# A change to a kernel

A Trainium2 kernel in raw Bass. Each change is traced through the code before it is run; then its result is given, and at the end why.

## The inputs

The reference program's inputs, by name, type and shape:

~~~text
x: float32 [3125, 256]
src: int32 [50000]
dst: int32 [50000]
edge_attr_128: float32 [50000, 128]
edge_attr_16: float32 [50000, 16]
edge_attr_64: float32 [50000, 64]
edge_weight1: float32 [50000, 1]
L0_gnn_W_in2f: float32 [256, 256]
L0_gnn_Wf1: float32 [64, 256]
L0_gnn_bf1: float32 [256]
L0_gnn_Wf2: float32 [256, 256]
L0_gnn_bf2: float32 [256]
L0_gnn_Wo1: float32 [256, 256]
L0_gnn_bo1: float32 [256]
L0_gnn_Wo2: float32 [256, 256]
L0_gnn_bo2: float32 [256]
L0_ffn_router_w: float32 [8, 256]
L0_ffn_w1: float32 [8, 256, 256]
L0_ffn_b1: float32 [8, 256]
L0_ffn_w2: float32 [8, 256, 256]
L0_ffn_b2: float32 [8, 256]
L1_gnn_W_l: float32 [256, 256]
L1_gnn_b_l: float32 [256]
L1_gnn_W_r: float32 [256, 256]
L1_gnn_b_r: float32 [256]
L1_gnn_W_e: float32 [16, 256]
L1_gnn_att: float32 [4, 64]
L1_gnn_W_res: float32 [256, 256]
L1_gnn_bias: float32 [256]
L1_ffn_Wg: float32 [256, 8]
L1_ffn_bg: float32 [8]
L1_ffn_W1: float32 [8, 256, 1024]
L1_ffn_b1: float32 [8, 1024]
L1_ffn_W2: float32 [8, 1024, 256]
L1_ffn_b2: float32 [8, 256]
L2_gnn_W1: float32 [256, 128]
L2_gnn_b1: float32 [128]
L2_gnn_W2: float32 [128, 64]
L2_gnn_b2: float32 [64]
L2_gnn_W3: float32 [64, 128]
L2_gnn_b3: float32 [128]
L2_gnn_W4: float32 [128, 256]
L2_gnn_b4: float32 [256]
L2_ffn_Wr: float32 [256, 8]
L2_ffn_br: float32 [8]
L2_ffn_W1: float32 [8, 256, 256]
L2_ffn_b1: float32 [8, 256]
L2_ffn_g1: float32 [8, 256]
L2_ffn_be1: float32 [8, 256]
L2_ffn_m1: float32 [8, 256]
L2_ffn_v1: float32 [8, 256]
L2_ffn_W2: float32 [8, 256, 256]
L2_ffn_b2: float32 [8, 256]
L2_ffn_g2: float32 [8, 256]
L2_ffn_be2: float32 [8, 256]
L2_ffn_m2: float32 [8, 256]
L2_ffn_v2: float32 [8, 256]
L2_ffn_Wo: float32 [8, 256, 256]
L2_ffn_bo: float32 [8, 256]
L3_gnn_Wn: float32 [256, 256]
L3_gnn_bn: float32 [256]
L3_gnn_We: float32 [256, 128]
L3_gnn_be: float32 [256]
L3_gnn_attn: float32 [1, 1, 256]
L3_ffn_gate_w: float32 [256, 8]
L3_ffn_gate_b: float32 [8]
L3_ffn_w1: float32 [8, 256, 1024]
L3_ffn_b1: float32 [8, 1024]
L3_ffn_w2: float32 [8, 1024, 256]
L3_ffn_b2: float32 [8, 256]
~~~

## The kernel

This version passes the check below. Parts that the changes do not touch are left out, as marked.

~~~python
from contextlib import ExitStack
import numpy as np
import concourse.bass as bass
from concourse import mybir
F32 = mybir.dt.float32
I32 = mybir.dt.int32
BF16 = mybir.dt.bfloat16
ALU = mybir.AluOpType
ACT = mybir.ActivationFunctionType
AX = mybir.AxisListType
P = 128
N = 3125
D = 256
DC = D // P
E = 50000
NT = -(-N // P)
NP = NT * P
TAIL = N - (NT - 1) * P
EC = E // P
EX = E - EC * P
PAIR = 2 * P
BATCH = 4
# ... lines 23 to 34 left out
UN = 5
NI = NT // UN
assert NT % UN == 0
def at(tensor, t, width):
    if isinstance(t, int):
        return tensor[:, t * width:(t + 1) * width]
    return tensor[:, bass.ds(t * width, width)]
# ... lines 42 to 49 left out
        self.number, self.far, self.near = at_column, at_column + 1, at_column + 2
# ... lines 51 to 55 left out
        self.keep = s.sb(f"keep_{key}", [P, PAIRS])
class Chain:
    def __init__(self, eng, sem, base=0):
        self.eng, self.sem, self.base, self.n = eng, sem, base, 0
# ... lines 60 to 73 left out
    def sb(self, name, shape, dt=F32):
        return self.ctx.enter_context(self.nc.sbuf_tensor(f"{self.name}_{name}", shape, dt))
    def ps(self, name, shape, dtype=F32):
        return self.ctx.enter_context(self.nc.psum_tensor(f"{self.name}_{name}", shape, dtype))
    def sem(self, name):
        self.sems.append(self.nc.alloc_semaphore(f"{self.name}_{name}"))
        return self.sems[-1]
class Net:
# ... lines 82 to 87 left out
        self.before = s.sb("before", [P, P])
# ... lines 89 to 91 left out
        self.columns = s.sb("columns", [P, P])
# ... lines 93 to 95 left out
        self.work = s.sb("work", [P, NT * 260])
# ... lines 97 to 106 left out
    def table(self, width):
        if width not in self.tables:
            self.tables[width] = self.nc.dram_tensor(f"table{width}", [NP, width], F32, kind="Internal").ap()
# ... lines 110 to 112 left out
def column(vector):
    return vector.rearrange("(p o) -> p o", o=1)
# ... lines 115 to 118 left out
def tiled(ap, width):
    return ap.rearrange("p (t d) -> p t d", d=width)
# ... lines 121 to 124 left out
class Front:
# ... lines 126 to 132 left out
        self.ps = s.ps("turn", [P, 2, 512])
# ... lines 134 to 171 left out
    def take(self, dve, q, k, fill):
        dve.wait_ge(self.turned, q + 1)
        fill(at(self.xn, k, D)).then_inc(self.normed, 1)
    def turn(self, pe, net, q, k, width=D, tick=None):
        pe.wait_ge(self.normed, q + 1)
        pe.wait_ge(self.xT_ready, bank_free(q, k))
        if tick is not None:
            pe.sem_inc(tick, 1)
        for lo in range(0, width, P):
            n = min(P, width - lo)
            ins = pe.transpose(self.ps[0:n, k % 2, lo:lo + P], self.xn[:, k * D + lo:k * D + lo + n], net.ident[:, :])
        ins.then_inc(self.turned, 1)
    def keep(self, act, q, k, rows=P, chunks=DC):
        act.wait_ge(self.turned, UN + q + 1)
        act.wait_ge(self.projected, q + 1)
        act.activation(self.xT[0:rows, k * D:k * D + chunks * P], self.ps[0:rows, k % 2, 0:chunks * P], ACT.Copy).then_inc(self.xT_ready, 1)
# ... lines 188 to 234 left out
class Numbering:
    def __init__(self, s, shared, to, near, far, weight):
        self.to, self.near, self.far, self.weight = to, near, far, weight
# ... lines 238 to 245 left out
    def shared(s):
        wide, one = [P, EC + 1], [P, NT]
# ... lines 248 to 263 left out
    def vector(self, dve, net):
        to, near, far = self.to, self.near, self.far
# ... lines 266 to 319 left out
        for lo, hi, p in ((0, EC, P), (EC, EC + 1, EX)):
# ... lines 321 to 333 left out
class Scatter:
    def __init__(self, s, net, to, columns, ring, chunks, first=0, last=True):
        self.to, self.a, self.columns, self.ring, self.chunks = to, net.a, columns, ring, chunks
        assert first % columns == 0
        self.ahead = first // columns
        self.rec = [s.sb(f"rec_{to.key}{b}", [P, columns * to.width]) for b in range(ring)]
# ... lines 340 to 349 left out
    def load(self, sp, q, i, b):
        if not isinstance(i, int) or i:
            sp.wait_ge(self.scattered[b], i * 16 * self.columns)
        rec = tiled(self.rec[b][:, :], self.to.width)
# ... lines 354 to 370 left out
    def load_left(self, sp):
        for b in range(self.ring):
            sp.wait_ge(self.scattered[b], self.chunks // self.ring * 16 * self.columns)
        for n, (j, w_j, p) in enumerate(self.left):
            rec = tiled(self.rec[n][0:p, 0:w_j * self.to.width], self.to.width)
# ... lines 376 to 409 left out
def l0_gnn_nodes(net):
# ... lines 411 to 416 left out
    with ExitStack() as ctx:
# ... lines 418 to 439 left out
        def _(sp):
# ... lines 441 to 446 left out
            for to in (net.by_src, net.by_dst):
                sp.dma_start(to.records.rearrange("(p n t) r -> p n (t r)", p=P, t=BLANKS),
                             blank[to.key][:, :].unsqueeze(1).to_broadcast([P, ST // BLANKS, BLANKS * to.width])).then_inc(to.blanked, 16)
# ... lines 450 to 468 left out
        def _(dve):
            for to in (net.by_src, net.by_dst):
                dve.memset(blank[to.key][:, :], 0.0).then_inc(blank_step, 1)
            for n, to in enumerate((net.by_src, net.by_dst)):
                dve.wait_ge(blank_step, n + 1)
                dve.memset(tiled(blank[to.key][:, :], to.width)[:, :, to.near:to.near + 1], -1.0).then_inc(blank_step, 1)
# ... lines 475 to 487 left out
        def _(pe):
# ... lines 489 to 491 left out
            with pe.Fori(0, NI) as i:
                for k in range(UN):
                    t = i * UN + k
                    f.turn(pe, net, t, k)
# ... lines 496 to 500 left out
        def _(act):
# ... lines 502 to 504 left out
            for i in range(NI):
                if i >= 2:
                    act.wait_ge(h_stored[i % 2], 16 * (i // 2))
                for k in range(UN):
                    t = i * UN + k
                    f.keep(act, t, k)
                    act.wait_ge(f.projected, UN + t + 1)
                    act.activation(at(h, i % 2 * UN + k, D), ps[:, k % 2, 0:D], ACT.Copy).then_inc(h_ready, 1)
                act.wait_ge(h_ready, UN + (i + 1) * UN)
                act.dma_start(node_rows(table, i * UN, UN), tiled(at(h, i % 2, UN * D), D)).then_inc(h_stored[i % 2], 16)
            act.wait_ge(h_stored[0], 48)
# ... lines 516 to 521 stand in the diff
        self.rec = [s.sb(f"rec{b}", [P, BATCH * self.n]) for b in range(RING)]
        self.idx = [s.sb(f"idx{b}", [P, BATCH], I32) for b in range(RING)]
        self.rows = [s.sb(f"rows{b}", [P, BATCH * width]) for b in range(RING)]
        self.onehot = [s.sb(f"onehot{b}", [P, BATCH * P]) for b in range(RING)]
        self.rec_loaded = [s.sem(f"rec_loaded{b}") for b in range(RING)]
        self.hot_ready = s.sem("hot_ready")
# ... lines 528 to 531 left out
        self.pool_tick = s.sem("pool_tick")
        self.pe_tick = s.sem("pe_tick")
    def load_batch(self, sp, q, b):
        sp.wait_ge(self.rec_free, q + 1)
        sp.dma_start(tiled(self.rec[b][:, :], self.n), batch_records(self.placed.records, q, self.lo, self.placed.width))\
# ... lines 537 to 543 left out
    def gather_batch(self, pool, q, b):
        pool.wait_ge(self.hot_ready, q + 1)
        pool.wait_ge(self.rows_free, q + 1)
        pool.sem_inc(self.pool_tick, 1)
        for k in range(BATCH):
            pool.indirect_dma_start(at(self.rows[b], k, self.width), None, self.table,
                                    bass.IndirectOffsetOnAxis(self.idx[b][:, k:k + 1], 0)).then_inc(self.rows_loaded[b], 16)
    def gather(self, pool):
        with pool.Fori(0, NB // RING) as i:
            for b in range(RING):
                self.gather_batch(pool, i * RING + b, b)
    def column(self, b, c, k=None):
        c -= self.lo
        if k is None:
            return tiled(self.rec[b][:, :], self.n)[:, :, c]
        return self.rec[b][:, k * self.n + c:k * self.n + c + 1]
    def columns(self, b, k, c, w):
        c -= self.lo
        return self.rec[b][:, k * self.n + c:k * self.n + c + w]
    def hot(self, eng, q, i, b, tick=None):
        eng.wait_ge(self.rec_loaded[b], i * 16 + 16)
# ... lines 565 to 575 stand in the diff
    deepest = max(lag for lag, _ in stages)
    assert deepest <= ring and total % ring == 0
    def alone(t):
        for lag, step in stages:
            q = t - lag
            if 0 <= q < total:
                step(q, q // ring, q % ring)
    for t in range(ring):
        alone(t)
    with eng.Fori(0, total // ring - 1) as j:
        for u in range(ring):
            for lag, step in stages:
                b = (u - lag) % ring
                i = j + 1 if u >= lag else j
                step(i * ring + b, i, b)
    for t in range(total, total + deepest):
        alone(t)
def block_of(eng, placed, pair):
    return eng.value_load(placed.block_row[0:1, bass.ds(pair, 1)], min_val=0, max_val=NT - 1)
def open_sums(net, pe, ps, opens):
    width = ps.shape[1]
    for lo in range(0, width, 512):
        n = min(512, width - lo)
        ins = pe.matmul(ps[:, lo:lo + n], net.zeros[:, 0:P], net.zeros[:, 0:n], start=opens, stop=not opens)
    return ins
BESIDE = EC // NB * NB
def l0_gnn_edges(net):
    nc, a = net.nc, net.a
    HC = D // P
    WIDE = BATCH * P
    with ExitStack() as ctx:
# ... lines 607 to 614 left out
        half = s.sb("half", [P, 1])
        rbfT = [s.sb(f"rbfT{b}", [64, WIDE]) for b in range(RING)]
        raised = [s.sb(f"raised{c}", [P, WIDE]) for c in range(HC)]
        hidT = [s.sb(f"hidT{b}", [P, HC * WIDE]) for b in range(RING)]
        shifted = s.sb("shifted", [P, BATCH * D])
        msg = [s.sb(f"msg{b}", [P, BATCH * D]) for b in range(RING)]
        total = [s.sb(f"total{k}", [P, D]) for k in range(TWO)]
        ps_t = s.ps("ps_t", [64, WIDE])
        ps_h = s.ps("ps_h", [P, HC, 512])
# ... lines 624 to 630 left out
        raise_step = s.sem("raise_step")
        powered = s.sem("powered")
        logged = s.sem("logged")
        hid_ready = s.sem("hid_ready")
# ... lines 635 to 643 left out
        def _(sp):
            sp.dma_start(wf1[:, :], a["L0_gnn_Wf1"]).then_inc(loaded, 16)
            sp.dma_start(wf2[:, :].rearrange("p (c n) -> p c n", c=HC), chunked(a["L0_gnn_Wf2"])).then_inc(loaded, 16)
            for c in range(HC):
                sp.dma_start(bf1[:, c:c + 1], column(a["L0_gnn_bf1"][c * P:(c + 1) * P])).then_inc(loaded, 16)
# ... lines 649 to 664 left out
        def _(dve):
            dve.sem_inc(g.rec_free, RING)
            dve.sem_inc(g.rows_free, RING)
            dve.memset(net.work[:, 0:NT * D], 0.0).then_inc(cleared, 1)
            dve.memset(total[(PAIRS - 1) % TWO][:, :], 0.0).then_inc(cleared, 1)
            dve.memset(half[:, :], 0.5).then_inc(cleared, 1)
            dve.wait_ge(loaded, 80)
            dve.tensor_scalar(bf1_ln2[:, :], bf1[:, :], -LN2, None, ALU.add).then_inc(cleared, 1)
            dve.sem_inc(hid_ready, HC)
# ... lines 674 to 677 left out
            def clamp(q, i, b):
                for c in range(HC):
                    dve.wait_ge(hidden, HC * q + c + 1)
                    dve.tensor_scalar(raised[c][:, :], ps_h[:, c, :], bf1[:, c:c + 1], CLAMP, ALU.add, ALU.min)\
                        .then_inc(raise_step, 1)
            def hide(q, i, b):
                for c in range(HC):
                    dve.wait_ge(logged, HC * q + c + 1)
                    dve.scalar_tensor_tensor(at(hidT[b], c, WIDE), ps_h[:, c, :], bf1_ln2[:, c:c + 1], raised[c][:, :],
                                             ALU.add, ALU.max).then_inc(hid_ready, 1)
            def message(q, i, b):
                g.wait_rows(dve, i, b)
                for k in range(TWO):
# ... lines 691 to 693 left out
                    dve.tensor_tensor(tiled(at(shifted, k, 2 * D), D), tiled(ps_w[:, k, 0:2 * D], D),
                                      bf2[:, :].unsqueeze(1).to_broadcast([P, 2, D]), ALU.add).then_inc(shifted_ready, 1)
# ... lines 696 to 703 left out
            def add(q, i, b):
                for k in range(TWO):
                    n = q * TWO + k
                    dve.wait_ge(summed, n + 1)
                    dve.wait_ge(total_ready, n + TWO)
                    dve.wait_ge(flushed, n + 1)
                    dve.scalar_tensor_tensor(total[k][:, :], total[1 - k][:, :], g.placed.keep[:, bass.ds(n, 1)],
                                             ps_s[:, k, 0:D], ALU.mult, ALU.add).then_inc(total_ready, 1)
            skewed(dve, (1, clamp), (0, lambda q, i, b: g.hot(dve, q, i, b)), (2, message), (1, hide), (3, add))
        @block.tensor
        def _(pe):
            pe.sem_inc(g.hot_free, RING)
            pe.wait_ge(loaded, 80)
            def turn(q, i, b):
                pe.wait_ge(g.rec_loaded[b], i * 16 + 16)
                pe.wait_ge(rbf_ready, q + 1)
                pe.sem_inc(g.pe_tick, 1)
                for k in range(BATCH):
                    ins = pe.transpose(at(ps_t, k, P), g.columns(b, k, 0, 64), net.ident[:, :])
                ins.then_inc(turned, 1)
            def hide(q, i, b):
                pe.wait_ge(rbf_ready, q + 2)
                for c in range(HC):
                    pe.wait_ge(hid_ready, HC * q + c + 1)
                    pe.matmul(ps_h[:, c, :], wf1[:, c * P:(c + 1) * P], rbfT[b][:, :], start=True, stop=True)\
                        .then_inc(hidden, 1)
            def filter(q, i, b):
                pe.wait_ge(hid_ready, HC * q + 2 * HC)
# ... lines 732 to 740 left out
            def add(q, i, b):
                for k in range(TWO):
                    n = q * TWO + k
                    pe.wait_ge(msg_ready, n + TWO + 1)
                    pe.wait_ge(total_ready, n + 1)
                    for m in range(2):
                        ins = pe.matmul(ps_s[:, k, 0:D], at(g.onehot[b], 2 * k + m, P), at(msg[b], 2 * k + m, D),
                                        start=m == 0, stop=m == 1)
                    ins.then_inc(summed, 1)
                pe.wait_ge(summed, q * TWO + TWO)
                pe.sem_inc(g.hot_free, 1)
            skewed(pe, (1, hide), (2, filter), (0, turn), (3, add))
        @block.scalar
        def _(act):
# ... lines 755 to 757 left out
            def turn(q, i, b):
                act.wait_ge(turned, q + 1)
                act.activation(rbfT[b][:, :], ps_t[:, :], ACT.Copy).then_inc(rbf_ready, 1)
            def power(q, i, b):
                for c in range(HC):
                    act.wait_ge(raise_step, HC * q + c + 1)
                    act.activation(raised[c][:, :], raised[c][:, :], ACT.Exp).then_inc(powered, 1)
                for c in range(HC):
                    act.wait_ge(powered, HC * q + c + 1)
                    act.activation(raised[c][:, :], raised[c][:, :], ACT.Ln, bias=half[:, :], scale=0.5).then_inc(logged, 1)
            def flush(q, i, b):
                for k in range(TWO):
                    n = q * TWO + k
                    blk = block_of(act, g.placed, n)
# ... lines 772 to 774 left out
                    act.activation(at(net.work, blk, D), total[k][:, :], ACT.Copy).then_inc(flushed, 1)
            skewed(act, (1, power), (0, turn), (4, flush))
THIRD = (0, 1, 2, 0, 1)
def third_free(q):
    return UN + q - 1
def l0_gnn_update(net):
# ... lines 781 to 784 left out
    with ExitStack() as ctx:
        s = net.scope("l0u", ctx)
        f = Front(s)
        scatter = Scatter(s, net, net.by_dst, JC, DEEP, CHUNKS, first=BESIDE)
        wo1 = s.sb("wo1", [P, DC * D])
        wo2 = s.sb("wo2", [P, DC * D])
        bo1 = s.sb("bo1", [P, DC])
# ... lines 792 to 798 stand in the diff
        loaded = s.sem("loaded")
# ... lines 800 to 805 stand in the diff
        added = s.sem("added")
        block = ctx.enter_context(nc.Block())
        @block.sync
        def _(sp):
            for w, into in (("L0_gnn_Wo1", wo1), ("L0_gnn_Wo2", wo2)):
                sp.dma_start(into[:, :].rearrange("p (c n) -> p c n", c=DC), chunked(a[w])).then_inc(loaded, 16)
            for c in range(DC):
                sp.dma_start(bo1[:, c:c + 1], column(a["L0_gnn_bo1"][c * P:(c + 1) * P])).then_inc(loaded, 16)
# ... lines 814 to 822 left out
            scatter.scatter_left(pool)
        @block.vector
        def _(dve):
            link = Chain(dve, set_up)
# ... lines 827 to 833 stand in the diff
                dve.tensor_tensor(at(net.x, t, D), at(net.x, t, D), bo2[:, :], ALU.add).then_inc(biased, 1)
# ... lines 835 to 882 stand in the diff
    return pe.transpose(out, rows, net.ident[0:rows.shape[0], 0:rows.shape[0]])
def moe(net, name, router, bias, layers, last, last_bias):
    nc, a = net.nc, net.a
    with ExitStack() as ctx:
# ... lines 887 to 890 left out
        moe_front(net, name, logits, router, xT=xT)
        choose("all")(net, name, logits, bias, mix)
        moe_bias(net, name, mix, a[last_bias], net.x)
        moe_experts(net, name, xT, mix, net.x, layers, a[last])
def moe_front(net, name, logits, router, keeps_tokens=False, xT=None, xn=None):
    nc, a = net.nc, net.a
    by_expert = router.shape[0] == EXPERTS
    with ExitStack() as ctx:
# ... lines 899 to 909 left out
        pool_tick = s.sem("pool_tick")
# ... lines 911 to 920 left out
        def _(pool):
            pool.sem_inc(copied, UN)
            with pool.Fori(0, NI) as i:
                for k in range(UN):
                    t = i * UN + k
                    if xn is not None:
                        pool.wait_ge(f.normed, t + 1)
                        pool.sem_inc(pool_tick, 1)
# ... lines 929 to 931 left out
                    pool.sem_inc(pool_tick, 1)
# ... lines 933 to 936 left out
        def _(dve):
# ... lines 938 to 953 left out
            def keep(t, i, k):
                if keeps_tokens:
                    dve.wait_ge(f.normed, t + 1)
                    dve.tensor_tensor(at(net.x, t, D), at(net.x, t, D), at(f.xn, k, D), ALU.add).then_inc(kept, 1)
            def logit(t, i, k):
                dve.wait_ge(f.projected, UN + t + 1)
                dve.sem_inc(dve_tick, 1)
                dve.tensor_copy(at(logits, t, EXPERTS), ps[:, THIRD[k], 0:EXPERTS]).then_inc(logits_ready, 1)
            skewed(dve, (0, normalize), (1, keep), (3, logit), ring=UN, total=NT)
        @block.tensor
        def _(pe):
# ... lines 965 to 971 left out
            def project(t, i, k):
                pe.wait_ge(f.xT_ready, UN + t + 1)
                pe.wait_ge(logits_ready, third_free(t))
# ... lines 975 to 1003 left out
def choose(kind):
    def stage(net, name, logits, bias, mix):
        nc = net.nc
        with ExitStack() as ctx:
# ... lines 1008 to 1018 left out
            total = s.sb("total", [P, NT])
# ... lines 1020 to 1024 left out
            powered = s.sem("powered")
# ... lines 1026 to 1046 left out
            def _(act):
                power = {"probs": probs, "pair": total, "all": probs, "capacity": probs}[kind]
# ... lines 1049 to 1160 left out
def moe_bias(net, name, mix, bias, acc):
    nc = net.nc
    with ExitStack() as ctx:
# ... lines 1164 to 1182 left out
        def _(dve):
            dve.sem_inc(added, UN)
            def take(t, i, b):
# ... lines 1186 to 1188 left out
            def add(t, i, b):
                dve.wait_ge(biases, UN + t + 1)
                dve.tensor_tensor(at(acc, t, D), at(acc, t, D), ps[:, THIRD[b], 0:D], ALU.add).then_inc(added, 1)
            skewed(dve, (0, take), (3, add), ring=UN, total=NT)
        @block.tensor
        def _(pe):
# ... lines 1195 to 1197 left out
            def turn(t, i, b):
                pe.wait_ge(taken, t + 1)
                pe.wait_ge(kept, third_free(t))
                pe.sem_inc(tick, 1)
                pe.transpose(ps_t[:, THIRD[b], 0:P], own[b][:, :], net.ident[:, :]).then_inc(turned, 1)
# ... lines 1203 to 1208 left out
        def _(act):
            act.sem_inc(kept, UN)
            def keep(t, i, b):
                act.wait_ge(turned, UN + t + 1)
                act.wait_ge(biases, t + 1)
                act.activation(ownT[b][:, :], ps_t[:, THIRD[b], 0:P], ACT.Copy).then_inc(kept, 1)
            skewed(act, (0, keep), ring=UN, total=NT)
def moe_experts(net, name, xT, mix, acc, layers, last):
# ... lines 1217 to 1222 left out
    with ExitStack() as ctx:
# ... lines 1224 to 1233 left out
        ps_h = s.ps("ps_h", [P, 4, 512])
# ... lines 1235 to 1271 left out
        def _(pe):
# ... lines 1273 to 1278 left out
            def expert(i, e, b):
                pe.wait_ge(w_loaded[b], i * WL + WL)
                pe.sem_inc(pe_tick, 1)
                with pe.Fori(0, NI) as g:
                    q = e * NI + g
                    for l in range(len(layers)):
                        for c in range(halves[l]):
                            half, m = divmod(c, widths[l + 1])
# ... lines 1287 to 1290 left out
                            for k in range(widths[l]):
                                rhs = xT[:, bass.ds(k * NP + g * GROUP + half * PART, PART)] if l == 0 else \
                                    hT[l - 1][:, k * GROUP + half * PART:k * GROUP + (half + 1) * PART]
                                lo = (k * widths[l + 1] + m) * P
# ... lines 1295 to 1312 left out
        def _(act):
# ... lines 1314 to 1319 left out
            with act.Fori(0, EXPERTS // 2) as i:
                for b in range(2):
# ... lines 1322 to 1329 left out
                    with act.Fori(0, NI) as g:
                        q = e * NI + g
                        for l, (_, vs, func) in enumerate(layers):
# ... lines 1333 to 1335 left out
                            for c in range(halves[l]):
                                half, m = divmod(c, widths[l + 1])
                                act.wait_ge(products, q * H + starts[l] + c + 1)
                                act.activation(hT[l][:, m * GROUP + half * PART:m * GROUP + (half + 1) * PART],
                                               ps_h[:, c % 4, 0:PART], func,
                                               bias=own[l][0][:, m:m + 1],
                                               scale=own[l][1][:, m:m + 1] if len(vs) > 1 else 1.0)\
                                    .then_inc(active, 1)
        @block.vector
        def _(dve):
# ... lines 1346 to 1356 left out
            for l, (_, vs, _) in enumerate(layers):
                if len(vs) > 1:
                    bias, gain, shift, mean, var = (t[:, :] for t in vec[l])
# ... lines 1360 to 1384 left out
def moe_sparse(net, name, router, bias, kind, choices, groups, w1, b1, func, w2, b2, keeps_tokens=False):
# ... lines 1386 to 1390 left out
        moe_front(net, name, logits, router, keeps_tokens, xn=xn)
# ... lines 1392 to 1412 left out
def moe_groups(net, name, to, w1, b1, func, w2, b2):
    nc, a = net.nc, net.a
    F = a[w1].shape[2]
    FC = F // P
    BANKS = FC // 2
    TILES = SLICE // P
    with ExitStack() as ctx:
# ... lines 1420 to 1430 left out
        ps_h = s.ps("ps_h", [P, BANKS, 512])
# ... lines 1432 to 1449 left out
        pool_tick = s.sem("pool_tick")
# ... lines 1451 to 1473 left out
        def _(pe):
# ... lines 1475 to 1480 left out
            def turn(g, i, b):
                pe.wait_ge(rows_loaded[b], i * 16 + 16)
                pe.wait_ge(xT_ready, g + 1)
                pe.sem_inc(pe_tick, 1)
                for c in range(DC):
                    for t in range(TILES):
                        ins = pe.transpose(ps_t[:, c * SLICE + t * P:c * SLICE + (t + 1) * P],
                                           rows[b][:, t * D + c * P:t * D + (c + 1) * P], net.ident[:, :])
                ins.then_inc(turned, 1)
            def hide(g, i, b):
# ... lines 1491 to 1511 left out
        def _(act):
# ... lines 1513 to 1515 left out
            def activate(g, i, b):
                e = expert_of(act, g)
                act.wait_ge(outs, (g + 1) * TILES)
                for n in range(BANKS):
                    act.wait_ge(hidden, (g + 2) * BANKS + n + 1)
                    act.sem_inc(act_tick, 1)
                    for m in (2 * n, 2 * n + 1):
                        ins = act.activation(at(hT[b], m, SLICE), ps_h[:, n, (m % 2) * SLICE:(m % 2 + 1) * SLICE], func,
                                             bias=b1_cols[:, bass.ds(e * FC + m, 1)])
# ... lines 1525 to 1527 left out
        def _(dve):
# ... lines 1529 to 1533 left out
            def keep(g, i, b):
                dve.wait_ge(turned, g + 3)
                dve.wait_ge(hidden, (g + 1) * BANKS)
                dve.tensor_copy(xT[b][:, :], ps_t[:, :]).then_inc(xT_ready, 1)
# ... lines 1538 to 1620 left out
def edge_means(net):
    nc = net.nc
    placed = net.by_dst
    lo = placed.first["edge_attr_16"]
    W = 17
    firsts = [sum(1 for a, _ in ATTR_PRODUCTS if a < n) for n in range(4)]
    with ExitStack() as ctx:
        s = net.scope("means", ctx)
        n = placed.width - lo
        rec = [s.sb(f"rec{b}", [P, BATCH * n]) for b in range(RING)]
        onehot = [s.sb(f"onehot{b}", [P, BATCH * P]) for b in range(RING)]
# ... lines 1632 to 1641 left out
        onehot_ready = s.sem("onehot_ready")
# ... lines 1643 to 1662 left out
        def _(sp):
# ... lines 1664 to 1667 left out
            def keep(q, i, b):
                sp.wait_ge(kept, RING + q + 1)
                sp.dma_start(net.attr_parts[bass.ds(q * P, P), :], partsT[b][:, :]).then_inc(stored[b], 16)
# ... lines 1671 to 1674 left out
        def _(pe):
# ... lines 1676 to 1678 left out
            def add(q, i, b):
                blocks = [block_of(pe, placed, q * TWO + k) for k in range(TWO)]
                pe.wait_ge(onehot_ready, q + 1)
                for k in range(BATCH):
                    ins = pe.matmul(at(ps, blocks[k // 2], W), at(onehot[b], k, P), rec[b][:, k * n:k * n + W],
                                    start=False, stop=False)
                pe.wait_ge(third_ready, q + 1)
                pe.wait_ge(kept, q + 1)
                pe.sem_inc(pe_tick, 1)
                for k in range(BATCH):
                    ins = pe.transpose(at(ps_t[:, b, :], k, P), at(parts[b], k, P), ident[:, :])
                ins.then_inc(turned, 1)
            skewed(pe, (2, add))
            open_sums(net, pe, ps, False).then_inc(closed, 1)
        @block.scalar
        def _(act):
            act.sem_inc(kept, RING)
            def first(q, i, b):
                act.wait_ge(loaded[b], i * 16 + 16)
                act.wait_ge(turned, q + 1)
                act.activation(copies(parts[b], 0), repeated(tiled(rec[b][:, :], n)[:, :, 0:16], 0), ACT.Copy).then_inc(first_ready, 1)
            def second(q, i, b):
                act.wait_ge(rest_ready, q + 1)
                act.activation(copies(parts[b], 1), repeated(tiled(rest[b][:, :], 16), 1), ACT.Copy).then_inc(second_ready, 1)
            def keep(q, i, b):
                act.wait_ge(turned, RING + q + 1)
                if not isinstance(i, int) or i:
                    act.wait_ge(stored[b], i * 16)
                act.sem_inc(act_tick, 1)
                act.activation(partsT[b][:, :], ps_t[:, b, 0:BATCH * P], ACT.Copy).then_inc(kept, 1)
            skewed(act, (0, first), (1, second), (3, keep))
            act.wait_ge(to_root, 1)
            act.activation(root[:, :], root[:, :], ACT.Sqrt).then_inc(rooted, 1)
        @block.vector
        def _(dve):
            link = Chain(dve, chain)
            dve.tensor_copy(ident[:, :], net.ident[:, :]).then_inc(ident_ready, 1)
# ... lines 1716 to 1725 stand in the diff
                                  copies(parts[b], 0)[:, :, 0, :], ALU.subtract).then_inc(rest_ready, 1)
            def last(q, i, b):
                dve.wait_ge(second_ready, q + 1)
                dve.tensor_tensor(copies(parts[b], 2), repeated(tiled(rest[b][:, :], 16), 2),
                                  copies(parts[b], 1)[:, :, 0:firsts[3] - firsts[2], :], ALU.subtract).then_inc(third_ready, 1)
            skewed(dve, (2, last), (1, take), (0, hot))
            dve.wait_ge(closed, 1)
            sums = tiled(ps[:, :], W)
            link(dve.tensor_scalar(found[:, :], sums[:, :, 16], 1.0, None, ALU.max))
            link(dve.reciprocal(found[:, :], found[:, :]))
            link(dve.tensor_tensor(tiled(net.mean16[:, :], 16), sums[:, :, 0:16],
                                   found[:, :].unsqueeze(2).to_broadcast([P, NT, 16]), ALU.mult))
# ... lines 1738 to 1741 left out
def gat_edges(net, name, heads, each, table, lo, logits_of, tops=None):
    nc = net.nc
    KH = BATCH * heads
    W = heads * (each + 1)
    UNITS = -(-heads // 2)
    FLUSH = 1 if tops is None else 2
    placed = net.by_dst
    with ExitStack() as ctx:
        s = net.scope(name, ctx)
        g = Gather(s, net, placed, table, table.shape[1], lo)
        nodehot = [s.sb(f"nodehot{b}", [P, BATCH * P]) for b in range(RING)]
# ... lines 1753 to 1760 left out
        power = [s.sb(f"power{b}", [P, KH]) for b in range(RING)]
        weighted = s.sb("weighted", [P, BATCH * W])
        total = [s.sb(f"total{k}", [P, W]) for k in range(TWO)]
# ... lines 1764 to 1779 left out
        powered = s.sem("powered")
# ... lines 1781 to 1799 left out
        def _(dve):
            dve.memset(net.work[:, 0:NT * W], 0.0).then_inc(cleared, 1)
# ... lines 1802 to 1805 left out
            dve.tensor_scalar(fresh[:, :], placed.keep[:, :], -1.0, HUGE, ALU.add, ALU.mult).then_inc(fresh_step, 1)
# ... lines 1807 to 1826 left out
            def raise_first(q, i, b):
                n = q * TWO
                dve.wait_ge(topped, (n + 1) * UNITS + 2)
# ... lines 1830 to 1832 left out
            def raise_second(q, i, b):
                n = q * TWO
                dve.wait_ge(topped, (n + TWO) * UNITS + 2)
# ... lines 1836 to 1843 left out
            def fall(q, i, b):
                dve.wait_ge(spread_top, q + 1)
                dve.tensor_tensor(power[b][:, :], logit[b][:, :], ps_top, ALU.subtract).then_inc(power_step, 1)
                dve.wait_ge(power_step, 2 * q + 1)
                dve.tensor_scalar(power[b][:, :], power[b][:, :], 0.0, None, ALU.min).then_inc(power_step, 1)
            def add(k):
                def step(q, i, b):
                    n = q * TWO + k
                    if k == 0:
                        dve.wait_ge(shrunk, q + 1)
                    dve.wait_ge(summed, n + TWO + 1)
                    dve.wait_ge(flushed, (n + 1) * FLUSH)
                    dve.wait_ge(total_ready, n + TWO)
                    for h in range(heads):
                        own = slice(h * (each + 1), (h + 1) * (each + 1))
                        ins = dve.scalar_tensor_tensor(total[k][:, own], total[1 - k][:, own], shrink[b][:, k * heads + h:k * heads + h + 1],
                                                       ps_s[:, k, own], ALU.mult, ALU.add)
                    ins.then_inc(total_ready, 1)
# ... lines 1862 to 1868 stand in the diff
            pe.sem_inc(g.hot_free, RING)
            pe.sem_inc(summed, TWO)
            logits.start_tensor(pe)
            def turn(q, i, b):
                pe.wait_ge(g.hot_ready, q + 1)
                pe.wait_ge(nodehot_ready, q + 1)
                for k in range(BATCH):
                    ins = pe.transpose(at(ps_hot, k, P), at(g.onehot[b], k, P), net.ident[:, :])
                ins.then_inc(hot_turned, 1)
            def turn_logits(k):
                def step(q, i, b):
                    pe.wait_ge(logit_ready, q + 1)
                    for h0 in range(0, heads, 2):
                        n = (q * TWO + k) * UNITS + h0 // 2
                        side = (k * UNITS + h0 // 2) % 2
                        pe.wait_ge(topped, n + 1)
                        for h in range(h0, min(h0 + 2, heads)):
                            for m in range(2):
                                c = (2 * k + m) * heads + h
                                lo = (h - h0) * PAIR + m * P
                                ins = pe.transpose(ps_row[:, side, lo:lo + P], logit[b][:, c:c + 1].to_broadcast([P, P]),
# ... lines 1890 to 1892 left out
            def add(q, i, b):
                for k in range(TWO):
                    n = q * TWO + k
                    pe.wait_ge(weighted_ready, n + 1)
                    pe.wait_ge(total_ready, n + 1)
                    for m in (2 * k, 2 * k + 1):
                        ins = pe.matmul(ps_s[:, k, 0:W], at(g.onehot[b], m, P), at(weighted, m, W), start=m == 2 * k, stop=m > 2 * k)
                    ins.then_inc(summed, 1)
# ... lines 1901 to 1911 left out
        def _(act):
# ... lines 1913 to 1918 left out
            def turn(q, i, b):
                act.wait_ge(hot_turned, q + 1)
                act.activation(outside[b][:, :], ps_hot[:, :], ACT.Copy, bias=-HUGE, scale=HUGE)
                act.activation(nodehot[b][:, :], ps_hot[:, :], ACT.Copy).then_inc(nodehot_ready, 1)
            def shrinks(q, i, b):
                act.wait_ge(shrink_ready, q * TWO + TWO)
                act.activation(shrink[b][:, :], shrink[b][:, :], ACT.Exp).then_inc(shrunk, 1)
            def weigh(q, i, b):
                act.wait_ge(power_step, 2 * q + 2)
                act.activation(power[b][:, :], power[b][:, :], ACT.Exp).then_inc(powered, 1)
                g.wait_rows(act, i, b)
                act.wait_ge(powered, q + 1)
                for k in range(TWO):
                    act.wait_ge(summed, q * TWO + k + 1)
                    for m in (2 * k, 2 * k + 1):
                        out = by_head(at(weighted, m, W), each + 1)
                        for h in range(heads):
                            lo = m * g.width + h * each
                            act.activation(out[:, h, 0:each], g.rows[b][:, lo:lo + each], ACT.Copy,
                                           scale=power[b][:, m * heads + h:m * heads + h + 1])
# ... lines 1939 to 1942 left out
            def flush(q, i, b):
                for k in range(TWO):
# ... lines 1945 to 1951 left out
                    act.activation(at(net.work, blk, W), total[k][:, :], ACT.Copy).then_inc(flushed, 1)
            skewed(act, (3, shrinks), (3, weigh), (0, turn), (4, flush))
class L1Logits:
    SLOPE = 0.2
    def __init__(self, net, xr, att, s, g, ps_x, nodehot, logit, logit_ready, nodehot_ready):
        self.net, self.xr, self.att, self.g = net, xr, att, g
# ... lines 1958 to 1961 left out
        self.attrT = [s.sb(f"attrT{b}", [P, BATCH * P], BF16) for b in range(RING)]
# ... lines 1963 to 1972 left out
        self.pool_tick = s.sem("e_pool_tick")
    def load(self, sp):
        sp.dma_start(self.we[:, :], self.net.a["L1_gnn_W_e"]).then_inc(self.loaded, 16)
        sp.wait_ge(self.split_step, 5)
        for n, (_, part) in enumerate(ATTR_PRODUCTS):
            sp.dma_start(self.we_parts[n * 16:(n + 1) * 16, :], self.we_part[part][:, :]).then_inc(self.parts_laid, 16)
# ... lines 1979 to 1988 stand in the diff
        dve.wait_ge(self.loaded, 16)
        for n in range(3):
            dve.tensor_copy(self.we_part[n][:, :], self.we[:, :]).then_inc(self.split_step, 1)
            dve.wait_ge(self.split_step, 2 * n + 1)
# ... lines 1993 to 1997 left out
    def start_scalar(self, act):
        pass
    def blocks(self, pe, q):
        self.block = [block_of(pe, self.g.placed, q * TWO + k) for k in range(TWO)]
# ... lines 2002 to 2030 left out
    def multiply(self, pool, q):
        for k in range(TWO):
            e = tiled(self.e[k][:, :], D)
            pool.wait_ge(self.bent, q * TWO + k + 1)
            pool.sem_inc(self.pool_tick, 1)
            pool.tensor_tensor(e, e, self.att[:, :].unsqueeze(1).to_broadcast([P, 2, D]), ALU.mult).then_inc(self.times_att, 1)
# ... lines 2037 to 2056 left out
def l1_nodes(net, xr, res, att, own_logit):
# ... lines 2058 to 2061 left out
    with ExitStack() as ctx:
# ... lines 2063 to 2082 left out
        def _(sp):
# ... lines 2084 to 2089 left out
            for i in range(NI):
                sp.wait_ge(xl_ready, (i + 1) * UN)
                sp.dma_start(node_rows(table, i * UN, UN), tiled(at(xl, i, UN * D), D)).then_inc(stored, 16)
            sp.wait_ge(stored, NI * 16)
        @block.vector
        def _(dve):
# ... lines 2096 to 2101 left out
            def left(t, i, k):
                dve.wait_ge(f.projected, UN + t + 1)
                dve.tensor_tensor(at(xl, t, D), ps[:, THIRD[k], 0:D], bs["b_l"][:, :], ALU.add).then_inc(xl_ready, 1)
            def right(t, i, k):
                dve.tensor_tensor(at(xr, t, D), ps[:, THIRD[k], D:2 * D], bs["b_r"][:, :], ALU.add).then_inc(xr_ready, 1)
            def residual(t, i, k):
                dve.tensor_tensor(at(res, t, D), ps[:, THIRD[k], 512:512 + D], bs["bias"][:, :], ALU.add)
# ... lines 2109 to 2127 left out
        def _(pe):
            f.start_tensor(pe)
            pe.wait_ge(loaded, 128)
            def turn(t, i, k):
                pe.wait_ge(mean_taken, t + 1)
                pe.wait_ge(f.xT_ready, bank_free(t, k))
                pe.sem_inc(pe_tick, 1)
                pe.transpose(f.ps[0:16, k % 2, D:D + P], mean[k][:, :], net.ident[:, :])
                f.turn(pe, net, t, k)
# ... lines 2137 to 2144 left out
        def _(act):
            f.start_scalar(act)
            f.root(act, net)
            def keep(t, i, k):
                act.wait_ge(f.turned, UN + t + 1)
                act.wait_ge(f.projected, t + 1)
                act.activation(meanT[k][:, :], f.ps[0:16, k % 2, D:D + P], ACT.Copy)
                f.keep(act, t, k)
            skewed(act, (0, keep), ring=UN, total=NT)
def l1_finish(net, res, own_logit, top):
# ... lines 2155 to 2157 left out
    with ExitStack() as ctx:
# ... lines 2159 to 2161 left out
        total = s.sb("total", [P, NT * H])
# ... lines 2163 to 2168 left out
        powered = s.sem("powered")
# ... lines 2170 to 2252 left out
def gcn_nodes(net, name, source, out, w_in=None, weights=None, before=None, after=None, final=False):
# ... lines 2254 to 2259 left out
    with ExitStack() as ctx:
# ... lines 2261 to 2291 left out
        def _(dve):
# ... lines 2293 to 2313 left out
            def scale(t, i, k):
# ... lines 2315 to 2377 left out
class L3Logits:
    SLOPE = 0.01
    def __init__(self, net, wide, s, g, ps_x, nodehot, logit, logit_ready, nodehot_ready):
        self.net, self.wide, self.g, self.logit, self.logit_ready = net, wide, g, logit, logit_ready
# ... lines 2382 to 2391 left out
    def hot(self, dve, q, i, b):
        self.g.hot(dve, q, i, b)
# ... lines 2394 to 2423 left out
def l3_gnn(net):
    with ExitStack() as ctx:
        s = net.scope("l3", ctx)
        wide = s.sb("wide", [P, P])
# ... lines 2428 to 2430 left out
def l3_nodes(net, wide):
# ... lines 2432 to 2434 left out
    with ExitStack() as ctx:
# ... lines 2436 to 2478 left out
        def _(dve):
# ... lines 2480 to 2493 left out
            def bias(t, i, k):
# ... lines 2495 to 2554 left out
        net = Net(nc, arrays, ctx)
# ... lines 2556 to 2584 left out
~~~

## The check

Each version is built for the chip and then run in the instruction-level simulator with its race detector on. The run must end, and the outputs must be finite and agree with the reference within bounds. A version can fail by a data race, a semaphore race, a deadlock, NaN or inf, wrong values, a read of memory that it has not written, or a refusal by the build. The simulator fills memory that was never written with NaN and refuses most reads of bytes that still belong to an earlier tile.

## Change 1, to the kernel above

~~~diff
--- before.py
+++ after.py
@@ -516,6 +516,10 @@
             act.wait_ge(h_stored[1], 32)
 LN2 = float(np.log(2.0))
 CLAMP = 80.0
+def mark_nodes(eng, net, onehot, near):
+    wide = [P, BATCH, P]
+    return eng.tensor_tensor(tiled(onehot[:, :], P), net.columns[:, :].unsqueeze(1).to_broadcast(wide),
+                             near.unsqueeze(2).to_broadcast(wide), ALU.is_equal)
 class Gather:
     def __init__(self, s, net, placed, table, width, lo):
         self.net, self.placed, self.table, self.width, self.lo, self.n = net, placed, table, width, lo, placed.width - lo
@@ -565,11 +569,14 @@
         eng.wait_ge(self.hot_free, q + 1)
         if tick is not None:
             eng.sem_inc(tick, 1)
+            eng.tensor_copy(self.idx[b][:, :], self.column(b, self.placed.far))
+            for k in range(BATCH):
+                ins = eng.tensor_scalar(at(self.onehot[b], k, P), self.net.columns[:, :], self.column(b, self.placed.near, k),
+                                        None, ALU.is_equal)
+            ins.then_inc(self.hot_ready, 1)
+            return
         eng.tensor_copy(self.idx[b][:, :], self.column(b, self.placed.far))
-        for k in range(BATCH):
-            ins = eng.tensor_scalar(at(self.onehot[b], k, P), self.net.columns[:, :], self.column(b, self.placed.near, k),
-                                    None, ALU.is_equal)
-        ins.then_inc(self.hot_ready, 1)
+        mark_nodes(eng, self.net, self.onehot[b], self.column(b, self.placed.near)).then_inc(self.hot_ready, 1)
     def wait_rows(self, eng, i, b):
         eng.wait_ge(self.rows_loaded[b], i * 16 * BATCH + 16 * BATCH)
 def skewed(eng, *stages, ring=RING, total=NB):
@@ -792,7 +799,8 @@
         bo1_ln2 = s.sb("bo1_ln2", [P, DC])
         bo2 = s.sb("bo2", [P, D])
         half = s.sb("half", [P, 1])
-        raised = [s.sb(f"raised{b}", [P, D]) for b in range(UN)]
+        raised = net.work[:, 0:NT * D]
+        lowered = s.sb("lowered", [P, NT * D])
         hidT = [s.sb(f"hidT{b}", [P, D]) for b in range(UN)]
         ps_h = s.ps("ps_h", [P, 3, 512])
         ps_m = s.ps("ps_m", [P, 3, 512])
@@ -800,6 +808,7 @@
         set_up = s.sem("set_up")
         raise_step = s.sem("raise_step")
         powered = s.sem("powered")
+        logged = s.sem("logged")
         hid_ready = s.sem("hid_ready")
         updates = s.sem("updates")
         biased = s.sem("biased")
@@ -827,7 +836,7 @@
             dve.wait_ge(loaded, 80)
             link(dve.memset(half[:, :], 0.5))
             link(dve.tensor_scalar(bo1_ln2[:, :], bo1[:, :], -LN2, None, ALU.add))
-            dve.sem_inc(hid_ready, UN)
+            dve.sem_inc(raise_step, UN)
             dve.sem_inc(added, UN)
             def take(t, i, b):
                 f.take(dve, t, b, lambda xn: dve.tensor_copy(xn, at(net.work, t, D)))
@@ -835,48 +844,57 @@
             def clamp(t, i, b):
                 dve.wait_ge(f.projected, UN + t + 1)
                 for c in range(DC):
-                    ins = dve.tensor_scalar(at(raised[b], c, P), at(ps_h[:, THIRD[b], :], c, P), bo1[:, c:c + 1], CLAMP, ALU.add, ALU.min)
+                    of_ps = at(ps_h[:, THIRD[b], :], c, P)
+                    dve.tensor_scalar(at(lowered, t * DC + c, P), of_ps, bo1_ln2[:, c:c + 1], None, ALU.add)
+                    ins = dve.tensor_scalar(at(raised, t * DC + c, P), of_ps, bo1[:, c:c + 1], CLAMP, ALU.add, ALU.min)
                 ins.then_inc(raise_step, 1)
             def hide(t, i, b):
-                dve.wait_ge(powered, 2 * t + 2)
-                for c in range(DC):
-                    ins = dve.scalar_tensor_tensor(at(hidT[b], c, P), at(ps_h[:, THIRD[b], :], c, P), bo1_ln2[:, c:c + 1],
-                                                   at(raised[b], c, P), ALU.add, ALU.max)
-                ins.then_inc(hid_ready, 1)
+                dve.wait_ge(logged, i + 1)
+                dve.wait_ge(updates, t + 1)
+                dve.tensor_tensor(hidT[b][:, :], at(raised, t, D), at(lowered, t, D), ALU.max).then_inc(hid_ready, 1)
             def add(t, i, b):
-                dve.wait_ge(updates, t + 1)
+                dve.wait_ge(updates, UN + t + 1)
                 dve.wait_ge(biased, t + 1)
                 dve.tensor_tensor(at(net.x, t, D), at(net.x, t, D), ps_m[:, THIRD[b], 0:D], ALU.add).then_inc(added, 1)
-            skewed(dve, (3, hide), (2, clamp), (0, take), (4, add), ring=UN, total=NT)
+            skewed(dve, (2, clamp), (0, take), ring=UN, total=NT)
+            skewed(dve, (0, hide), (2, add), ring=UN, total=NT)
         @block.tensor
         def _(pe):
             f.start_tensor(pe)
             pe.wait_ge(loaded, 80)
             def hide(t, i, b):
                 pe.wait_ge(f.xT_ready, UN + t + 1)
-                pe.wait_ge(hid_ready, third_free(t))
+                pe.wait_ge(raise_step, third_free(t))
                 for m in range(DC):
                     for c in range(DC):
                         ins = pe.matmul(at(ps_h[:, THIRD[b], :], m, P), wo1[:, c * D + m * P:c * D + (m + 1) * P], f.lhsT(b, c),
                                         start=c == 0, stop=c == DC - 1)
                 ins.then_inc(f.projected, 1)
             def update(t, i, b):
-                pe.wait_ge(hid_ready, UN + t + 1)
+                pe.wait_ge(hid_ready, t + 1)
                 pe.wait_ge(added, third_free(t))
                 for c in range(DC):
                     ins = pe.matmul(ps_m[:, THIRD[b], 0:D], at(hidT[b], c, P), at(wo2, c, D), start=c == 0, stop=c == DC - 1)
                 ins.then_inc(updates, 1)
-            skewed(pe, (4, update), (0, lambda t, i, b: f.turn(pe, net, t, b)), (1, hide), ring=UN, total=NT)
+            skewed(pe, (0, lambda t, i, b: f.turn(pe, net, t, b)), (1, hide), ring=UN, total=NT)
+            pe.sem_inc(updates, UN)
+            skewed(pe, (0, update), ring=UN, total=NT)
         @block.scalar
         def _(act):
             f.start_scalar(act)
             act.wait_ge(set_up, 1)
-            def power(t, i, b):
-                act.wait_ge(raise_step, t + 1)
-                act.activation(raised[b][:, :], raised[b][:, :], ACT.Exp).then_inc(powered, 1)
-                act.wait_ge(powered, 2 * t + 1)
-                act.activation(raised[b][:, :], raised[b][:, :], ACT.Ln, bias=half[:, :], scale=0.5).then_inc(powered, 1)
-            skewed(act, (0, lambda t, i, b: f.keep(act, t, b)), (2, power), ring=UN, total=NT)
+            def power(i):
+                act.wait_ge(raise_step, (i + 2) * UN)
+                act.activation(at(raised, i, UN * D), at(raised, i, UN * D), ACT.Exp).then_inc(powered, 1)
+            for i in range(NI):
+                for b in range(UN):
+                    f.keep(act, i * UN + b, b)
+                if i:
+                    power(i - 1)
+            power(NI - 1)
+            for i in range(NI):
+                act.wait_ge(powered, i + 1)
+                act.activation(at(raised, i, UN * D), at(raised, i, UN * D), ACT.Ln, bias=half[:, :], scale=0.5).then_inc(logged, 1)
 GROUP = UN * P
 PART = GROUP // 2
 def turn_rows(pe, net, out, rows):
@@ -1716,10 +1734,7 @@
             def hot(q, i, b):
                 dve.wait_ge(loaded[b], i * 16 + 16)
                 dve.wait_ge(turned, q + 1)
-                for k in range(BATCH):
-                    c = k * n + placed.near - lo
-                    ins = dve.tensor_scalar(at(onehot[b], k, P), net.columns[:, :], rec[b][:, c:c + 1], None, ALU.is_equal)
-                ins.then_inc(onehot_ready, 1)
+                mark_nodes(dve, net, onehot[b], tiled(rec[b][:, :], n)[:, :, placed.near - lo]).then_inc(onehot_ready, 1)
             def take(q, i, b):
                 dve.wait_ge(first_ready, q + 1)
                 dve.tensor_tensor(tiled(rest[b][:, :], 16), tiled(rec[b][:, :], n)[:, :, 0:16],
@@ -1862,7 +1877,7 @@
                 return 4, step
             units = [tops_of(k, h0) for k in range(TWO) for h0 in range(0, heads, 2)]
             early, middle, late, hot = ((2, lambda q, i, b, part=part: part(dve, q, i, b)) for part in logits.vector_steps())
-            ends = ((3, fall), add(0), late, add(1)) if UNITS > 1 else (late, (0, hot[1]), (3, fall), add(0), add(1))
+            ends = ((3, fall), add(0), late, (0, hot[1]), add(1)) if UNITS > 1 else (late, (0, hot[1]), (3, fall), add(0), add(1))
             skewed(dve, *units[:UNITS + 1], (3, raise_first), *units[UNITS + 1:], early, (3, raise_second), middle, *ends)
         @block.tensor
         def _(pe):
@@ -1979,10 +1994,9 @@
     def load_batch(self, sp, q, b):
         sp.dma_start(self.attrT[b][:, :], self.net.attr_parts[bass.ds(q * P, P), :]).then_inc(self.attr_loaded[b], 16)
     def gather(self, pool):
-        skewed(pool, (0, lambda q, i, b: self.g.hot(pool, q, i, b, self.pool_tick)), (0, lambda q, i, b: self.g.gather_batch(pool, q, b)),
-               (2, lambda q, i, b: self.multiply(pool, q)))
+        skewed(pool, (0, lambda q, i, b: self.g.gather_batch(pool, q, b)), (2, lambda q, i, b: self.multiply(pool, q)))
     def hot(self, dve, q, i, b):
-        pass
+        self.g.hot(dve, q, i, b)
     def start_vector(self, dve):
         dve.sem_inc(self.x_read, TWO)
         dve.sem_inc(self.g.rec_free, RING)
~~~

### Trace

1. Hunks in order.
- `mark_nodes`: a new helper, one `tensor_tensor` `is_equal` over [128, 4, 128], reading `net.columns` and a strided record column.
- `Gather.hot`: the `tick` branch keeps the old code; without a tick, `mark_nodes` writes `onehot[b]`. Semaphore `hot_ready`.
- `l0_gnn_update`: `raised` now aliases `net.work`, `lowered` [128, 6400] is new, `logged` is new, and the `raise_step`, `hid_ready` and `updates` bases move. Vector and tensor loops split in two; scalar loops become Python loops. Banks `ps_h`, `ps_m`.
- `edge_means.hot`: uses `mark_nodes`.
- `gat_edges`: `(0, hot[1])` enters `ends` for `UNITS > 1`.
- `L1Logits`: `gather` loses `g.hot` on Pool; `hot` now calls `self.g.hot(dve, q, i, b)`.

2. `mark_nodes` operands. `near` is `tiled(rec)[:, :, c]`, [128, 4]; `unsqueeze(2)` and the broadcast give [128, 4, 128] with step 0 last. `columns.unsqueeze(1)` broadcasts to the same shape. Output and both inputs are fp32 in SBUF, all from partition 0, so the Vector-engine hazard of inputs in different quadrants is absent. Element (p, k, j) is `columns[p, j] == near[p, k]`, as the four removed instructions computed. In `edge_means` the index `placed.near - lo` inside block k equals the removed `k * n + placed.near - lo`. The increment sits on the writing instruction. Closed.

3. Update stage, first half. Is `ps_h` released correctly? `raise_step` starts at 5 and gains 1 per clamp. `pe.wait_ge(raise_step, third_free(t))` is `5 + t - 1`. Tile 3 reuses bank 0 of tile 0 and waits for 7, so clamps 0 and 1 are done. Tile 5 reuses bank 0 of tile 3 and waits for 9, so clamps 0 to 3 are done. Tile 24 uses slot 4, bank 1, last used by tile 22; its wait of 28 covers clamps 0 to 22. All four reads of a bank precede the increment on the second `tensor_scalar` of c = 1. Closed.

4. Does writing `raised` destroy `net.work` before `take` reads it? `clamp(t)` waits `f.projected >= UN + t + 1`. That needs `xT_ready` for t, which needs `turned`, which needs `normed` from `take(t)` itself. The copy of tile t is complete. Index `(t * 2 + c) * 128` stays in `t * 256 .. t * 256 + 255`, the tile's own range; 25 tiles end at 6400, inside 6500. Closed.

5. `bo1_ln2` is now read by the first clamp. `link(...)` receives an instruction already issued and can only order what follows it. Its body is left out, but it serves `reciprocal(found, found)` directly after the write of `found`, which needs a wait after each link. Nothing printed points to a fault.

6. Scalar queue. `power(i)` waits `(i + 2) * 5`: power(0) waits for 10, clamps 0 to 4; power(4) waits for 30, all 25. power(0) stands after keeps 5 to 9. Clamp 4 needs `hide(4)`, which on the tensor queue follows `turn(5)`, which needs `take(5)`; none needs a later scalar instruction. Exp is followed by Ln behind `powered >= i + 1`. `half` is behind `set_up >= 1`. Closed.

7. Second half. `updates` gets 5 from PE before any update. `hide(0)` waits for 1, met by that increment; `hide(5)` waits for 6, so update 0 has released `hidT[0]`. `hide` waits `logged >= i + 1`; at lag 0 the argument `i` is t // 5, also inside `Fori` as `j + 1`. `update(t)` waits `hid_ready >= t + 1`, right with the initial increment gone. `add(t)` waits `UN + t + 1`. `update(t)` needs adds through t - 2, while Vector step u issues `hide(u)` then `add(u - 2)`: no cycle. Tile 24 is added in the tail. The sum `max(ln(0.5 exp + 0.5), x + b - ln 2)` is unchanged. Space grows by 25600 - 5120 = 20480 bytes per partition; the stage total cannot be formed.

8. The L1 edge stage. `hot` moves to Vector. The waiters on its `hot_ready` are the tensor turn and Pool: `pool.wait_ge(self.hot_ready, q + 1)` in `gather_batch`. Pool now runs `(0, gather_batch), (2, multiply)`: at t = 0 gather(0), at t = 1 gather(1), at t = 2 gather(2) and then multiply(0).

9. Vector order at one step for `UNITS > 1` ends `... early(2), raise_second(3), middle(2), fall(3), add(0)(4), late(2), hot(0), add(1)(4)`. At t = 2 the lag-2 steps handle batch 0, and `hot(2)` follows `late(0)`. Does `late(0)` need multiply(0)? The body of `late` is left out, so the engines are enumerated. `multiply` waits `bent` and increments `times_att` after scaling `e[k]`; something must then sum `e` into `logit`, an SBUF tensor. TensorE writes PSUM only, as the Trainium skill's PSUM page states, and DMA does not add along a row. The scalar list is `shrinks, weigh, turn, flush`, none a logit step; Pool has only gather and multiply. That leaves the Vector parts of `logits`.

10. Could the sum belong to the previous batch, or precede `multiply`? `e` has only `TWO` buffers, one per k, and `early` and `middle` at lag 2 must fill and bend them before `bent` allows multiply. The next batch's `early` refills `e[0]`, so the sum for batch q must come after multiply(q) and before early(q + 1). The remaining lag-2 part is `late`, so `late(q)` must wait for `times_att` of batch q.

11. Values at t = 2: `hot_ready` is 2, from hot(0) and hot(1). Pool stands in gather(2) at `hot_ready >= 3`. Vector stands in late(0), needing `times_att` from multiply(0), which is behind gather(2) on Pool. The third `hot_ready` increment is hot(2), behind late(0) on Vector. Pool waits for Vector and Vector for Pool, with no other producer. The old order escaped because Pool made `hot_ready` itself before gather(2), without waiting for late(0).

12. The L3 form has hot after late too, but no Pool multiply is printed for it, so this cycle belongs to L1.

13. Weighing: the update stage's counts, banks and aliases close, and `mark_nodes` computes the same one-hot. The cycle at the third Pool trip of the L1 edge stage is independent of timing. It rests on `late` consuming `times_att`, forced by the two `e` buffers and the printed engine lists. The forecast is a deadlock; the unseen body of `late` and the unformed SBUF total are the residual doubt.

Verdict before the run: it deadlocks (chance of passing: 8 in 100).

### Result

The version deadlocked.

~~~text
DeadlockException: Deadlock detected!
simulate(): machine quiescent with 12 timeline(s) still parked — deadlock:
  Core 0: DVE waits for PL, PL waits for DVE.
  The program has branches, so an instruction said to be still to come may never run.
  Core 0: DVE is stuck at I-8855 (TensorReduce, kernel.py:2054): l1e_times_att (Sem148) is 0 and must be >= 1. PL I-8591 (TensorTensor, kernel.py:2050) would add 1, but comes 10 instructions after I-8576, where PL is stuck; 19 more instructions would add to it.
  Core 0: PL is stuck at I-8576 (EventSemaphore, just before kernel.py:553): l1e_hot_ready (Sem107) is 2 and must be >= 3. DVE I-8861 (TensorTensor, kernel.py:521) would add 1, but comes 4 instructions after I-8855, where DVE is stuck; 7 more instructions would add to it.
  Core 0: PE is stuck at I-9841 (EventS
~~~

## Trying a fix

Step 11 found it: DVE I-8855 is `late(0)` at `l1e_times_att` 0, needing 1; PL I-8576 is `gather_batch(2)` at `l1e_hot_ready` 2, needing 3. The `ends` line puts hot behind late. Hot must come first. PE's entry is cut off.

~~~diff
--- before.py
+++ after.py
@@ -1878,5 +1878,5 @@
             units = [tops_of(k, h0) for k in range(TWO) for h0 in range(0, heads, 2)]
             early, middle, late, hot = ((2, lambda q, i, b, part=part: part(dve, q, i, b)) for part in logits.vector_steps())
-            ends = ((3, fall), add(0), late, (0, hot[1]), add(1)) if UNITS > 1 else (late, (0, hot[1]), (3, fall), add(0), add(1))
+            ends = ((0, hot[1]), (3, fall), add(0), late, add(1)) if UNITS > 1 else (late, (0, hot[1]), (3, fall), add(0), add(1))
             skewed(dve, *units[:UNITS + 1], (3, raise_first), *units[UNITS + 1:], early, (3, raise_second), middle, *ends)
         @block.tensor
~~~

With hot(2) issued before late(0), gather(2) gets its third `hot_ready`, and multiply(0) can follow on Pool. Hot also stands before fall and add(0) of the same step, so neither of these holds back the `hot_ready` that the tensor turn of that batch waits for. Its buffers are free only by way of work on an older batch, issued in earlier steps. No count or space changes. Unseen tensor order, the releases of the record ring and a race behind the deadlock remain the doubts. Chance of passing: 82 in 100.

The patched version passed the check.

The run confirms that hot ahead of `late` ends the deadlock; the patched version was not run on a chip. The patch cures the fault and keeps hot on Vector. It gives up the place after `late`: `fall` and `add(0)` now queue behind hot as well. "Hot must come first" is too strong: by the printed lines, `multiply` ahead of `gather_batch` on Pool would also break this cycle. The forecast on when hot's buffers come free guesses at left-out lines.

## Why change 1 failed

The rule comes from the code and the message: each engine's stream is in order, so two waits that each sit ahead of the increment the other needs can never be met. Before the change, Pool's own queue order protected these lines.

A chip would hang too: the Trainium skill's page on hangs names an unsatisfiable set of semaphore waits as a cause. Not run there.

The trace in hindsight. The forecast was right. Steps 9 to 11 decided it. Steps 9 and 10 rested on the left-out body of `late`, inferring its wait from the two `e` buffers and the engine lists; the TensorReduce wait settles that Vector waits for `times_att` ahead of hot. Step 5 rested on the left-out body of `link`, and step 13 left the SBUF total open. The patched version keeps the update-stage hunks, so both doubts are settled as far as the simulator check goes. One detail of step 3 is false: bank 1, which tile 24 uses, was last used by tile 21 (slot 1), not by tile 22 (slot 2, bank 2). The wait of 28 covers clamp 21 as well, so the step's conclusion stands.

To carry over. When work that signals a semaphore moves to another engine's queue, list for one trip the order of waits and increments on the queues involved, lags included, and look for a cycle of waits, two as here or more, in which each stands ahead of the increment that another needs.
